# A change to a kernel

A Trainium2 kernel in raw Bass. Each change is traced through the code before it is run; then its result is given, and at the end why.

## The inputs

From the reference program:

~~~python
kernel_name = 'mk_flamingo_gated_d4_seqx_r8_027d01'
~~~

The reference program's inputs, by name, type and shape:

~~~text
x: float32 [32, 128, 128]
ctx_1024: float32 [32, 77, 128]
g_xattn: float32 [4]
g_ffn: float32 [4]
L0_xattn_Wq: float32 [128, 128]
L0_xattn_bq: float32 [128]
L0_xattn_Wk: float32 [128, 128]
L0_xattn_bk: float32 [128]
L0_xattn_Wv: float32 [128, 128]
L0_xattn_bv: float32 [128]
L0_xattn_Wo: float32 [128, 128]
L0_xattn_bo: float32 [128]
L0_ffn_router_w: float32 [8, 128]
L0_ffn_w1: float32 [8, 128, 512]
L0_ffn_w2: float32 [8, 512, 128]
L1_xattn_sim_alpha: float32 [1]
L1_xattn_sim_beta: float32 [1]
L1_ffn_router_w: float32 [8, 128]
L1_ffn_router_b: float32 [8]
L1_ffn_w1: float32 [8, 128, 512]
L1_ffn_b1: float32 [8, 512]
L1_ffn_w2: float32 [8, 512, 128]
L1_ffn_b2: float32 [8, 128]
L1_ffn_gamma: float32 [128]
L1_ffn_beta: float32 [128]
L2_xattn_Wq: float32 [128, 128]
L2_xattn_Wk: float32 [128, 128]
L2_xattn_Wv: float32 [128, 128]
L2_xattn_Wo: float32 [128, 128]
L2_ffn_m1: float32 [128, 64]
L2_ffn_m2: float32 [64, 8, 64]
L2_ffn_mb: float32 [8, 64]
L2_ffn_w1: float32 [128, 8, 64]
L2_ffn_w2: float32 [64, 8, 128]
L2_ffn_b2: float32 [128]
L3_xattn_gamma_media: float32 [128]
L3_xattn_beta_media: float32 [128]
L3_xattn_gamma_lat: float32 [128]
L3_xattn_beta_lat: float32 [128]
L3_xattn_Wq: float32 [128, 1024]
L3_xattn_bq: float32 [1024]
L3_xattn_Wkv: float32 [128, 2048]
L3_xattn_bkv: float32 [2048]
L3_xattn_Wo: float32 [1024, 128]
L3_xattn_bo: float32 [128]
L3_ffn_Wg: float32 [128, 8]
L3_ffn_Ws1: float32 [128, 256]
L3_ffn_Ws3: float32 [128, 256]
L3_ffn_Ws2: float32 [256, 128]
L3_ffn_We1: float32 [8, 128, 256]
L3_ffn_We3: float32 [8, 128, 256]
L3_ffn_We2: float32 [8, 256, 128]
~~~

## The kernel

This version passes the check below. Parts that the changes do not touch are left out, as marked.

~~~python
from contextlib import ExitStack
import concourse.bass as bass
from concourse import mybir
ALU = mybir.AluOpType
ACT = mybir.ActivationFunctionType
AX = mybir.AxisListType
F32 = mybir.dt.float32
BF16 = mybir.dt.bfloat16
F32R = mybir.dt.float32r
B = 32
S = 128
D = 128
KC = 77
HEADS = 16
DK = D // HEADS
HG = 4
NG = HEADS // HG
GB = 4
NGB = B // GB
GT = GB * S
E0, F0 = 8, 512
MX, MY, ML = 8, 64, 64
E3, F3 = 8, 256
H3 = 8
KV = KC + S
EPS = 1e-5
VPAD = D // HG + DK
DEPTH = 6
HALVES = 2
HBATCH = B // HALVES
TILE = 256
TILES = HBATCH * S * 2 // TILE + E0 - 1
SLOTS = TILES * TILE
PGROUPS = HBATCH // GB
SLOT_ROWS = 23
def wait(eng, sem, value):
    if isinstance(value, int) and value <= 0:
        return
    eng.wait_ge(sem, value)
def pipeline(eng, step, n=B, looped=None):
    looped = n - 2 if looped is None else looped
# ... lines 42 to 44 left out
    with eng.Fori(0, (looped - 2) // 2) as i:
        step(i * 2 + 2, 0, True, True, True)
        step(i * 2 + 3, 1, True, True, True)
    for i in range(looped, n - 2):
        step(i, i % 2, True, True, True)
# ... lines 50 to 62 stand in the diff
def row_of(ap):
    return ap.partition_broadcast(128)
def column_of(ap):
    return ap.rearrange("(p a) -> p a", a=1)
def allocate(nc, ctx):
    def sb(name, shape, dtype=F32):
        return ctx.enter_context(nc.sbuf_tensor(name, shape, dtype))
    m = Memory()
    m.x = sb("x_residual", [S, B, D])
    m.ctx = sb("context_rows", [KC, B, D])
    m.ctx_t = sb("context_transposed", [D, B * KC])
    m.moments = sb("x_moments", [S, B, 6])
    m.mean2 = sb("x_mean_doubled", [S, B])
    m.halves = sb("x_halves_difference", [S, B])
    m.var = sb("x_variance", [S, B])
# ... lines 78 to 83 stand in the diff
    m.one = sb("one", [128, 1])
    m.ident = sb("identity", [128, 128])
    m.ident_bf = sb("identity_bf16", [128, 128], BF16)
    m.group_mask = sb("head_in_group_mask", [128, HG])
    m.gate = sb("tanh_gates", [128, 8])
    m.down = sb("descending_count", [128, 128])
    m.earlier = sb("earlier_rows", [128, 128], BF16)
    m.all_ones = sb("all_ones", [128, 128], BF16)
# ... lines 92 to 94 left out
    m.scattered = {n: [ctx.enter_context(nc.semaphore(f"scattered_{h}_ffn{n}")) for h in range(HALVES)] for n in (0, 3)}
    m.gathered = {n: [ctx.enter_context(nc.semaphore(f"gathered_{k}_ffn{n}")) for k in range(4)] for n in (0, 3)}
    m.zeros = sb("zeros", [128, SLOT_ROWS, D])
    m.sorted_x = [nc.dram_tensor(f"sorted_x_{h}", (SLOTS, D), F32, kind="Internal").ap() for h in range(HALVES)]
    m.sorted_y = [nc.dram_tensor(f"sorted_y_{h}", (SLOTS, D), F32, kind="Internal").ap() for h in range(HALVES)]
    m.psum = ctx.enter_context(nc.psum_tensor("psum", [128, 8, 512], F32))
    m.wq0, m.wk0, m.wv0, m.wo0 = (sb(f"L0_w{c}", [D, D]) for c in "qkvo")
    m.wq2, m.wk2, m.wv2, m.wo2 = (sb(f"L2_w{c}_transposed", [D, D]) for c in "qkvo")
# ... lines 103 to 106 left out
    m.router_t = sb("L0_router_transposed", [D, E0])
# ... lines 108 to 139 left out
def prepare(nc, ctx, m, a):
    def sem(name):
        return ctx.enter_context(nc.semaphore(name))
# ... lines 143 to 148 left out
    m.scratch_cleared = sem("scratch_cleared")
# ... lines 150 to 154 left out
    with nc.Block() as block:
# ... lines 156 to 220 left out
        def _(pe):
# ... lines 222 to 233 left out
            nc.tensor.transpose(m.psum[:, 1, 0:E0], m.router_raw[:, :], m.ident[0:E0, 0:E0]).then_inc(tr_done, 1)
        @block.vector
        def _(dve):
            dve.wait_ge(ident_ready, 1)
            nc.vector.tensor_copy(m.ident_bf[:, :], m.ident[:, :]).then_inc(identb_ready, 1)
            nc.vector.tensor_reduce(m.group_mask[:, :], m.ident[:, :].rearrange("p (j h d) -> p h j d", h=HG, d=DK),
                                    AX.XY, ALU.add).then_inc(mask_ready, 1)
# ... lines 241 to 244 left out
            for b in range(B):
                dve.wait_ge(x_loaded[b * LOADS_X // B], 16)
                nc.vector.bn_stats(m.moments[:, b, :], m.x[:, b, :])
            dve.wait_ge(tanh_done, 1)
            nc.vector.tensor_scalar(m.row_bo0[:, :], m.row_bo0[:, :], m.gate[:, 0:1], None, ALU.mult).then_inc(gated, 1)
# ... lines 250 to 258 stand in the diff
    dve.wait_ge(parts_ready, before * 4 + 3)
# ... lines 260 to 282 stand in the diff
        xn = sb("xn", [S, 2, D])
        xt = sb("xt", [D, 2, S])
        qt = sb("qt", [D, 2, S])
        ktm = sb("kt_masked", [D, 2, HG, KC])
        vpad = sb("v_padded", [KC, 2, HEADS, VPAD])
        e = sb("exp_scores", [S, 2, HEADS, KC])
        negmax = sb("negated_max", [S, 2, n_rec], BF16)
        total = sb("softmax_sum", [S, 2, n_rec])
# ... lines 291 to 302 left out
        with nc.Block() as block:
            @block.gpsimd
            def _(pool):
                clear(pool)
                nc.gpsimd.memset(vpad[:, :, :, :], 0.0).then_inc(s["zeroed"], 1)
                def step(b, par, front, middle, back, tail):
                    if ahead(b, front):
                        wait(pool, s["v_in_psum"], b + 1)
                        nc.gpsimd.tensor_copy(cts[:, par, :], m.ctx_t[:, bass.ds((b + 2) * KC, KC)]).then_inc(s["ct_ready"], 1)
                    if front and layer == 0:
# ... lines 313 to 318 stand in the diff
                            heads = slice(g * HG, (g + 1) * HG)
                            rec = recip[:, par, :].unsqueeze(1) if over_heads else recip[:, par, heads].unsqueeze(2)
# ... lines 321 to 327 stand in the diff
                nc.scalar.activation(m.sd[:, :], m.var[:, :], ACT.Sqrt, bias=m.eps[:, 0:1]).then_inc(s["sd_ready"], 1)
                preload(nc, m, ACT.Exp)
                def copy_group(b, g):
                    wait(act, s["pt_in_psum"], (b - 1) * NG + g + 1)
                    wait(act, s["ot_in_psum"], b - 1)
                    nc.scalar.copy(pt[:, g * HG:(g + 1) * HG, :],
# ... lines 334 to 339 stand in the diff
                        if layer == 0:
                            nc.scalar.activation(ot[:, :], m.psum[:, 7, 0:S], ACT.Identity,
                                                 bias=m.bias_columns[:, 2:3]).then_inc(s["ot_ready"], 1)
                        else:
                            nc.scalar.copy(ot[:, :], m.psum[:, 7, 0:S]).then_inc(s["ot_ready"], 1)
                    if front:
                        wait(act, s["xt_in_psum"], b + 2)
                        wait(act, s["proj_in_psum"], b)
                        nc.scalar.copy(xt[:, nxt, :], m.psum[:, 6, 0:S]).then_inc(s["xt_ready"], 1)
# ... lines 349 to 351 left out
                    if middle:
                        wait(act, s["shifted"], b + 1)
                        wait(act, s["pt_in_psum"], (b - 1) * NG)
                        nc.scalar.activation(e[:, par, :, :].rearrange("p (j h) k -> p j (h k)", h=HG),
                                             m.psum[:, 0:NG, 0:HG * KC], ACT.Exp, scale=DK ** -0.5).then_inc(s["exp_ready"], 1)
                    if front:
                        wait(act, s["proj_in_psum"], b + 2)
                        wait(act, s["scores_done"], b)
                        if layer == 0:
                            nc.scalar.activation(qt[:, nxt, :], m.psum[:, 6, S:2 * S], ACT.Identity,
                                                 bias=m.bias_columns[:, 0:1]).then_inc(s["q_ready"], 1)
                        else:
                            nc.scalar.copy(qt[:, nxt, :], m.psum[:, 6, S:2 * S]).then_inc(s["q_ready"], 1)
                    if middle:
                        if isinstance(b, int) and b == 0:
                            act.wait_ge(s["zeroed"], 1)
                        wait(act, s["v_in_psum"], b + 1)
                        wait(act, s["ot_in_psum"], b - 1)
                        nc.scalar.copy(vpad[:, par, :, 0:DK], m.psum[0:KC, 6, 3 * S:4 * S].rearrange("p (h d) -> p h d", d=DK))\
# ... lines 371 to 384 stand in the diff
                        nc.vector.tensor_reduce(per_row(negmax, par), scores_view(), AX.XY if over_heads else AX.X,
                                                ALU.max, negate=True).then_inc(s["negmax_ready"], 1)
                    if tail:
                        wait(dve, s["y_done"], b - 1)
                        if layer == 0:
# ... lines 390 to 395 stand in the diff
                        nc.vector.tensor_copy(pt[:, 2 * HG:3 * HG, :], m.psum[0:KC, 4, :].rearrange("p (h s) -> p h s", s=S)).then_inc(pt_read[2], 1)
                    if front:
                        wait(dve, s["q_ready"], b + 2)
                        wait(dve, s["v_ready"], b + 1)
                        kin = m.psum[:, 6, 2 * S:2 * S + KC].unsqueeze(1).to_broadcast([D, HG, KC])
                        mask = m.group_mask[:, :].unsqueeze(2).to_broadcast([D, HG, KC])
                        nc.vector.scalar_tensor_tensor(ktm[:, nxt, :, :], kin, m.bias_columns[:, 1:2] if layer == 0 else 0.0,
                                                       mask, ALU.add, ALU.mult).then_inc(s["k_ready"], 1)
                    if ahead(b, front):
# ... lines 405 to 410 stand in the diff
                            wait(dve, s["sum_ready"], b)
                            nc.vector.tensor_tensor(partial[:, 0:8, :], e[:, par, 0:8, :], e[:, par, 8:16, :], ALU.add).then_inc(s["half_sums"], 1)
# ... lines 413 to 417 left out
                            nc.vector.tensor_tensor(total[:, par, :], partial[:, 12, :], partial[:, 13, :], ALU.add).then_inc(s["sum_ready"], 1)
                        else:
                            nc.vector.tensor_reduce(total[:, par, :], e[:, par, :, :], AX.X, ALU.add).then_inc(s["sum_ready"], 1)
                        wait(dve, s["sum_ready"], b + 1)
                        wait(dve, s["probs_ready"], (b - 1) * NG)
# ... lines 423 to 431 stand in the diff
                    if g >= 2:
# ... lines 433 to 438 stand in the diff
                    last.then_inc(s["pt_in_psum"], 1)
                def projections(b, par, nxt, front, middle):
# ... lines 441 to 448 left out
                    if front:
                        nc.tensor.matmul(m.psum[:, 6, S:2 * S], wq[:, :], xt[:, nxt, :], start=True, stop=True)
                        wait(pe, s["ct_ready"], b + 2)
                        nc.tensor.matmul(m.psum[:, 6, 2 * S:2 * S + KC], wk[:, :], cts[:, nxt, :], start=True, stop=True)\
# ... lines 453 to 458 stand in the diff
                        wait(pe, s["exp_ready"], b)
                        for j in range(NG):
                            rows = slice(32 * j, 32 * j + 32)
                            last = nc.tensor.matmul(m.psum[:, j, 0:HG * KC], qt[rows, par, :],
                                                    ktm[rows, par, :, :].rearrange("p h k -> p (h k)"), start=True, stop=True)
                        last.then_inc(s["scores_done"], 1)
                    if front:
# ... lines 466 to 468 left out
                        wait(pe, s["v_ready"], b)
# ... lines 470 to 475 stand in the diff
                    if back:
                        transposes(b, nxt, 0)
                        transposes(b, nxt, 1)
                    if middle:
                        wait(pe, s["negmax_ready"], b + 1)
                        for j in range(NG):
                            nm = negmax[:, par, :]
                            nm = nm.unsqueeze(1) if over_heads else nm[:, j * HG:(j + 1) * HG].unsqueeze(2)
                            last = nc.tensor.matmul(m.psum[:, j, 0:HG * KC].rearrange("p (h k) -> p h k", k=KC), m.ident_bf[:, :],
                                                    nm.to_broadcast([S, HG, KC]), start=False, stop=True, skip_group_check=True)
# ... lines 486 to 488 left out
                    if back:
                        transposes(b, nxt, 2)
                        transposes(b, nxt, 3)
# ... lines 492 to 497 stand in the diff
                            for h in range(HG):
                                for g in pair:
                                    at = (g * HG + h) * VPAD - h * DK
                                    lhs = vpad[:, nxt, :, :].rearrange("p h c -> p (h c)")[:, at:at + 32]
# ... lines 502 to 508 stand in the diff
            return ctx.enter_context(nc.sbuf_tensor(f"{name}_ffn{layer}", shape, dtype))
        self.layer = layer
        self.xn = sb("xn", [S, B, D])
        self.xts = sb("xt", [D, B * S if layer == 3 else 2 * GT])
        self.probs = sb("probs", [S, HALVES, HBATCH, E0])
        self.work, self.rec = sb("work", [S, HBATCH]), sb("weight_recip", [S, HBATCH])
        self.top = sb("top_probs", [S, 2, HBATCH])
        self.pick = sb("pick", [S, 2, HBATCH, E0])
        self.either = sb("picked_either", [S, HALVES, HBATCH * E0], BF16)
        self.total = sb("batch_totals", [S, E0, HBATCH])
        self.before = sb("before_in_batch", [S, E0, HBATCH])
        self.upto = sb("running_totals", [S, E0, HBATCH])
        self.count_i = sb("expert_tiles_int", [S, E0], mybir.dt.int32)
        self.count = sb("expert_tiles", [S, E0])
        self.first = sb("expert_first_tile", [S, E0])
        self.last = sb("expert_tiles_upto", [S, E0])
        self.rank = sb("slot_by_expert", [S, E0, HBATCH])
        self.product = sb("slot_products", [S, HBATCH, E0])
        self.slot_f = sb("slot_float", [S, 2, HBATCH])
        self.slot = sb("slot", [S, HALVES, 2, HBATCH], mybir.dt.uint32)
        self.weight = sb("expert_weight", [S, HALVES, 2, HBATCH])
        self.work_row = sb("tile_experts_passed", [1, TILES])
        self.passed = sb("tile_passed", [1, TILES, E0])
        self.expert = sb("tile_expert", [1, HALVES, TILES], mybir.dt.int32)
def pick_experts(nc, m, r, half, link, picked):
    p, wide = r.probs[:, half, :, :], [S, HBATCH, E0]
    def spread(t):
        return t.unsqueeze(2).to_broadcast(wide)
    down = m.down[:, 0:E0].unsqueeze(1).to_broadcast(wide)
    if r.layer == 0:
        link(nc.vector.tensor_reduce(r.work[:, :], p, AX.X, ALU.add))
        link(nc.vector.reciprocal(r.rec[:, :], r.work[:, :]))
        link(nc.vector.tensor_tensor(p, p, spread(r.rec[:, :]), ALU.mult))
    else:
        link(nc.vector.tensor_scalar(p, p, 1.0, None, ALU.add))
        link(nc.vector.reciprocal(p, p))
    for k in range(2):
        pk = r.pick[:, k, :, :]
        link(nc.vector.tensor_reduce(r.top[:, k, :], p, AX.X, ALU.max))
        link(nc.vector.tensor_tensor(pk, p, spread(r.top[:, k, :]), ALU.is_ge))
        link(nc.vector.tensor_tensor(pk, pk, down, ALU.mult))
        link(nc.vector.tensor_reduce(r.work[:, :], pk, AX.X, ALU.max))
        link(nc.vector.tensor_tensor(pk, pk, spread(r.work[:, :]), ALU.is_equal))
        if k == 0:
            link(nc.vector.scalar_tensor_tensor(p, pk, -4.0, p, ALU.mult, ALU.add))
    nc.vector.tensor_tensor(r.either[:, half, :].rearrange("p (b e) -> p b e", e=E0), r.pick[:, 0, :, :], r.pick[:, 1, :, :], ALU.add).then_inc(picked, 1)
def weigh_experts(nc, m, r, half, link):
    gate = m.gate[:, 4 + r.layer:5 + r.layer]
    link(nc.vector.scalar_tensor_tensor(r.work[:, :], r.top[:, 0, :], 1e-9 if r.layer == 0 else 0.0, r.top[:, 1, :], ALU.add, ALU.add))
    link(nc.vector.reciprocal(r.rec[:, :], r.work[:, :]))
    link(nc.vector.tensor_scalar(r.rec[:, :], r.rec[:, :], gate, 1.0 if r.layer == 0 else 1.0 / 3.0, ALU.mult, ALU.mult))
    link(nc.vector.tensor_tensor(r.weight[:, half, :, :], r.top[:, :, :], r.rec[:, :].unsqueeze(1).to_broadcast([S, 2, HBATCH]), ALU.mult))
def place_in_slots(nc, m, r, half, link, ranked):
    by_expert = [S, E0, HBATCH]
    link(nc.vector.tensor_tensor_scan(r.upto[:, :, :].rearrange("p e b -> p (e b)"), m.continues[:, :],
                                      r.total[:, :, :].rearrange("p e b -> p (e b)"), 0.0, ALU.mult, ALU.add))
    link(nc.vector.tensor_scalar(r.count_i[:, :], r.upto[:, :, HBATCH - 1], float(TILE - 1), None, ALU.add))
    link(nc.vector.tensor_scalar(r.count_i[:, :], r.count_i[:, :], TILE.bit_length() - 1, None, ALU.logical_shift_right))
    link(nc.vector.tensor_copy(r.count[:, :], r.count_i[:, :]))
    link(nc.vector.tensor_tensor_scan(r.last[:, :], m.ones8[:, :], r.count[:, :], 0.0, ALU.mult, ALU.add))
    link(nc.vector.tensor_tensor(r.first[:, :], r.last[:, :], r.count[:, :], ALU.subtract))
    link(nc.vector.tensor_tensor(r.upto[:, :, :], r.upto[:, :, :], r.total[:, :, :], ALU.subtract))
    link(nc.vector.scalar_tensor_tensor(r.rank[:, :, :], r.first[:, :].unsqueeze(2).to_broadcast(by_expert), float(TILE), r.upto[:, :, :],
                                        ALU.mult, ALU.add))
    link(nc.vector.tensor_tensor(r.rank[:, :, :], r.rank[:, :, :], r.before[:, :, :], ALU.add))
    for k in range(2):
        link(nc.vector.tensor_tensor(r.product[:, :, :], r.rank[:, :, :].rearrange("p e b -> p b e"), r.pick[:, k, :, :], ALU.mult))
        link(nc.vector.tensor_reduce(r.slot_f[:, k, :], r.product[:, :, :], AX.X, ALU.add))
    nc.vector.tensor_copy(r.slot[:, half, :, :], r.slot_f[:, :, :]).then_inc(ranked, 1)
def expert_of_tiles(nc, m, r, half, link, known):
    link(nc.vector.tensor_tensor(r.passed[:, :, :], m.tile_number[:, :].unsqueeze(2).to_broadcast([1, TILES, E0]),
                                 r.last[0:1, :].unsqueeze(1).to_broadcast([1, TILES, E0]), ALU.is_ge))
    link(nc.vector.tensor_reduce(r.work_row[:, :], r.passed[:, :, :], AX.X, ALU.add))
    nc.vector.tensor_scalar(r.expert[:, half, :], r.work_row[:, :], float(E0 - 1), None, ALU.min).then_inc(known, 1)
def sparse_experts(nc, m, sem, layer, r, router_t, packed, shared_weights, clear, out=None):
# ... lines 584 to 586 left out
    shared = shared_weights is not None
# ... lines 588 to 593 left out
    s = {n: sem(f"{n}_ffn{layer}") for n in names.split()}
    scattered, gathered = m.scattered[layer], m.gathered[layer]
    tile_loaded = [s[f"tile_loaded_{k}"] for k in range(DEPTH)]
    y_stored = [s[f"y_stored_{k}"] for k in range(2)]
    gate = m.gate[:, 4 + layer:5 + layer]
# ... lines 599 to 605 stand in the diff
            return ctx.enter_context(nc.sbuf_tensor(f"{name}_ffn{layer}", shape, dtype))
        xn, xts, probs, top, either, slot, weight, expert = r.xn, r.xts, r.probs, r.top, r.either, r.slot, r.weight, r.expert
# ... lines 608 to 610 left out
        silu = sb("silu", [128, 2, TILE]) if layer == 3 else None
# ... lines 612 to 626 left out
        with nc.Block() as block:
            @block.sync
            def _(sync):
# ... lines 630 to 634 left out
                def load(n):
                    k, half, j = n % DEPTH, n // TILES, n % TILES
                    if j == 0:
                        wait(sync, s["tiles_known"], half + 1 - PLACED)
# ... lines 639 to 641 left out
                    sync.dma_start(w[:, k, :], packed[bass.ds(e, 1)].rearrange("o p c -> p (o c)")).then_inc(tile_loaded[k], 16)
                    if j == 0:
                        sync.wait_ge(scattered[half], 16 * 2 * HBATCH)
# ... lines 645 to 648 left out
                if out is not None:
                    for g in range(NGB):
                        sync.wait_ge(s["combined"], (g + 1) * GB)
                        if shared:
                            sync.wait_ge(s["shared_added"], g + 1)
                        rows = slice(g * GB, (g + 1) * GB)
                        sync.dma_start(out[rows].rearrange("b s d -> s b d"), m.x[:, rows, :]).then_inc(s["stored"], 16)
                    sync.wait_ge(s["stored"], 16 * NGB)
# ... lines 657 to 663 stand in the diff
                        for k in range(2):
                            nc.gpsimd.indirect_dma_start(m.sorted_x[half][:, :], bass.IndirectOffsetOnAxis(slot[:, half, k, b:b + 1], 0),
                                                         xn[:, half * HBATCH + b, :], None).then_inc(scattered[half], 16)
                for half in range(HALVES):
# ... lines 668 to 670 left out
                    for b in range(HBATCH):
# ... lines 672 to 674 left out
                        for k in range(2):
                            nc.gpsimd.indirect_dma_start(yg[:, n % 4, k, :], None, m.sorted_y[half][:, :],
                                                         bass.IndirectOffsetOnAxis(slot[:, half, k, b:b + 1], 0)).then_inc(gathered[n % 4], 16)
            @block.scalar
            def _(act):
                act.wait_ge(s["var_ready"], 1)
                nc.scalar.activation(m.sd[:, :], m.var[:, :], ACT.Sqrt, bias=m.eps[:, 0:1]).then_inc(s["sd_ready"], 1)
                preload(nc, m, ACT.Exp)
                def exponent(half):
                    act.wait_ge(s["exp_wanted"], half + 1 - PLACED)
                    nc.scalar.activation(probs[:, half, :, :], probs[:, half, :, :], ACT.Exp,
# ... lines 686 to 693 stand in the diff
                        exponent(g // PGROUPS - 1)
                exponent(HALVES - 1)
                preload(nc, m, ACT.Gelu if layer == 0 else ACT.Silu)
# ... lines 697 to 728 left out
            def _(dve):
# ... lines 730 to 733 left out
                for g in range(FIRST_GROUP, NGB):
                    for t in range(GB):
                        at = g * GB + t
                        ins = nc.vector.tensor_scalar(xn[:, at, :], m.x[:, at, :], m.rstd[:, at:at + 1], m.shift[:, at:at + 1], ALU.mult, ALU.add)
                    ins.then_inc(s["xn_ready"], 1)
                count_links = [0]
                def link(ins):
                    count_links[0] += 1
                    ins.then_inc(s["link"], 1)
                    dve.wait_ge(s["link"], count_links[0])
                for half in range(PLACED, HALVES):
                    p = probs[:, half, :, :]
                    raw = logits_of(half).rearrange("p (b e) -> p b e", e=E0)
# ... lines 747 to 908 left out
    def link(ins):
        count[0] += 1
        assert count[0] <= length
        ins.then_inc(sem, 1)
        wait(eng, sem, done * length + count[0])
    return link
def competitive_attention(nc, m, sem, clear):
# ... lines 916 to 920 left out
    with ExitStack() as ctx:
        def sb(name, shape, dtype=F32):
            return ctx.enter_context(nc.sbuf_tensor(f"{name}_xattn1", shape, dtype))
        xn = sb("xn", [S, 2, GB, D])
# ... lines 925 to 935 left out
        with nc.Block() as block:
# ... lines 937 to 955 left out
            def _(act):
# ... lines 957 to 961 left out
                def step(g, par, front, middle, back):
                    nxt = 1 - par
                    if front:
                        wait(act, s["xt_in_psum"], g)
                        wait(act, s["xn_used"], g)
                        for t in range(GB):
                            at = (g + 1) * GB + t
                            ins = nc.scalar.activation(xn[:, nxt, t, :], m.x[:, at, :], ACT.Identity, scale=m.rstd[:, bass.ds(at, 1)],
                                                       bias=m.shift[:, bass.ds(at, 1)])
# ... lines 971 to 1075 left out
def dense_feed_forward(nc, m, sem, clear):
# ... lines 1077 to 1081 left out
    with ExitStack() as ctx:
        def sb(name, shape, dtype=F32):
            return ctx.enter_context(nc.sbuf_tensor(f"{name}_ffn1", shape, dtype))
        xn = sb("xn", [S, 2, GB, D])
# ... lines 1086 to 1091 left out
        mean2, halves, var, sd, rstd, shift = (sb(n, [S, GB]) for n in ("z_mean2", "z_halves", "z_var", "z_sd", "z_rstd", "z_shift"))
# ... lines 1093 to 1106 left out
                        nc.gpsimd.tensor_tensor(xv, xv, row_beta[:, :].unsqueeze(1).to_broadcast(wide), ALU.add).then_inc(s["moved"], 1)
# ... lines 1108 to 1221 left out
        def sb(name, shape, dtype=F32):
            return ctx.enter_context(nc.sbuf_tensor(f"{name}_ffn2", shape, dtype))
        xn = sb("xn", [S, 2, D])
# ... lines 1225 to 1228 left out
        top = sb("top_logit", [S, MX])
# ... lines 1230 to 1338 left out
                        nc.tensor.matmul(m.psum[:, 1 + par, :], low[:, par, :], m2[:, :], start=True, stop=True).then_inc(s["logits_in_psum"], 1)
# ... lines 1340 to 1353 left out
def latent_attention(nc, m, sem, r, clear):
# ... lines 1355 to 1364 left out
    with ExitStack() as ctx:
        def sb(name, shape, dtype=F32):
            return ctx.enter_context(nc.sbuf_tensor(f"{name}_xattn3", shape, dtype))
# ... lines 1368 to 1373 left out
        c_mean2, c_half, c_var, c_sd, c_rstd, c_shift = (sb(f"context_{n}", [KC, B]) for n in ("mean2", "half", "var", "sd", "rstd", "shift"))
        l_var, l_sd, l_scale, l_shift = (sb(f"latent_{n}", [S, B]) for n in ("var", "sd", "scale", "shift"))
# ... lines 1376 to 1383 left out
        total, recip = sb("softmax_sum", [S, 2, H3]), sb("softmax_recip", [S, 2, H3])
        ptc, ptl = sb("probs_t_context", [KC, H3 * S]), sb("probs_t_latents", [S, H3 * S])
        c = sb("heads_out", [D, H3, S])
        HB = 2
# ... lines 1388 to 1390 left out
        EARLY = HBATCH - GB
        ROUTE, LATE = EARLY + 1, HBATCH + 1
        TRANSPOSE_STEPS = (ROUTE + 2, ROUTE + 3, ROUTE + 4, LATE + 2)
        RANK = LATE + 3
        SCATTER = RANK + 2
        PER_STEP = 3
        scattered = m.scattered[3][0]
        def route_logits_at(b):
            return m.psum[:, 7, 384 + b * E0:384 + (b + 1) * E0]
        with nc.Block() as block:
# ... lines 1401 to 1431 left out
            def _(act):
# ... lines 1433 to 1446 left out
                def step(b, par, front, middle, back):
# ... lines 1448 to 1466 left out
                    if middle:
                        wait(act, s["pt_in_psum"], (b - 1) * 4)
                        wait(act, s["recip_ready"], b - 1)
                        for h in range(H3):
                            if h % HH == 0:
                                wait(act, s["shift_bias_ready"], b * 2 + h // HH + 1)
                            ins = nc.scalar.activation(e[:, par, h, :], m.psum[:, h // HB, (h % HB) * KV:(h % HB + 1) * KV], ACT.Exp,
# ... lines 1474 to 1480 left out
                    if isinstance(b, int) and b in (ROUTE, LATE):
                        lo, hi = (0, EARLY) if b == ROUTE else (EARLY, HBATCH)
# ... lines 1483 to 1488 left out
            def _(dve):
# ... lines 1490 to 1541 left out
                count_links = [0]
                def link(ins):
                    count_links[0] += 1
                    ins.then_inc(s["route_link"], 1)
                    dve.wait_ge(s["route_link"], count_links[0])
                def full(b, par, front, middle, back):
# ... lines 1548 to 1559 left out
                        nc.vector.tensor_copy(r.before[:, :, :], m.psum[:, 5, 0:HBATCH * E0].rearrange("p (b e) -> p e b", e=E0)).then_inc(s["route_counts_read"], 1)
# ... lines 1561 to 1568 left out
                    if at in (ROUTE + 1, LATE + 1):
                        lo, hi = (0, EARLY) if at == ROUTE + 1 else (EARLY, HBATCH)
                        rstd_of_x(nc, m, dve, s["route_sd"], s["route_rstd"], s["route_shift"], lo, hi, 0 if lo == 0 else 1)
                        for n in range(lo, hi):
                            ins = nc.vector.tensor_scalar(r.xn[:, n, :], m.x[:, n, :], m.rstd[:, n:n + 1], m.shift[:, n:n + 1], ALU.mult, ALU.add)
# ... lines 1574 to 1582 left out
                        expert_of_tiles(nc, m, r, 0, link, s["route_known"])
# ... lines 1584 to 1595 left out
                    if back:
# ... lines 1597 to 1601 left out
                        moved = nc.vector.bn_stats(m.moments[:, b - 1, :], m.x[:, b - 1, :])
# ... lines 1603 to 1607 left out
            def _(pe):
# ... lines 1609 to 1635 left out
                def route_logits(g):
# ... lines 1637 to 1715 left out
def store(nc, m, a, sem):
    stored = sem("stored")
# ... lines 1718 to 1722 left out
def program(nc, a, last_phase=99, first_phase=0):
    with ExitStack() as ctx:
        m = allocate(nc, ctx)
        previous = []
        def phase(build, *args, **more):
            held = []
            def sem(name):
                held.append(nc.alloc_semaphore(name))
                return held[-1]
            def clear(pool):
                for old in previous:
                    pool.sem_clear(old)
            build(nc, m, sem, *args, clear, **more)
            for old in previous:
# ... lines 1737 to 1753 stand in the diff
            with ExitStack() as held:
                r = Routing(nc, held, 3)
                phase(latent_attention, r)
                phase(sparse_experts, 3, r, m.wg3, a["L3_ffn_packed"], (a["L3_ffn_Ws1"], a["L3_ffn_Ws3"], a["L3_ffn_Ws2"]), out=a["out"])
        if last_phase < 8:
            store(nc, m, a, lambda n: ctx.enter_context(nc.semaphore(n)))
_OUTS = [((B, S, D), "float32")]
def kernel(**inputs):
# ... lines 1762 to 1774 left out
    for name in inputs:
        v = _np.ascontiguousarray(inputs[name])
        arrays[f"in_{name}_dram"] = v
        args[name] = nc.dram_tensor(f"in_{name}_dram", v.shape, _mybir.dt.from_np(v.dtype), kind="ExternalInput").ap()
    for i, (shape, dtype) in enumerate(_OUTS):
        args["out"] = nc.dram_tensor(f"out_{i}_dram", shape, _mybir.dt.from_np(_np.dtype(dtype)), kind="ExternalOutput").ap()
# ... lines 1781 to 1783 left out
~~~

## The check

Each version is built for the chip and then run in the instruction-level simulator with its race detector on. The run must end, and the outputs must be finite and agree with the reference within bounds. A version can fail by a data race, a semaphore race, a deadlock, NaN or inf, wrong values, a read of memory that it has not written, or a refusal by the build. The simulator fills memory that was never written with NaN and refuses most reads of bytes that still belong to an earlier tile. The race detector takes semaphore waits and drains, with what follows from them, as order. Queue order serves between TensorE's matmuls and transposes, except in the row-tile case below; on another engine it does not order a compute instruction's write after an earlier compute instruction's read, whatever the distance. It also counts as data races, when nothing orders them, two engines on one PSUM bank and 32-partition quadrant, reads included; two matmuls from different row tiles of one tiling mode into one bank and quadrant; and two Pool instructions in which different Q7 cores both read or both write the same 16 partitions, the cores being counted from each operand's start partition. A wait on an engine's compute instruction covers its earlier compute instructions. Most reads of SBUF or PSUM bytes last written under another tensor's name are refused, padding included.

## Change 1, to the kernel above

~~~diff
--- before.py
+++ after.py
@@ -50,13 +50,14 @@
     step(n - 2, 0, True, True, True)
     step(n - 1, 1, False, True, True)
     step(n, 0, False, False, True)
-def pipeline4(eng, step, n=B):
+def pipeline4(eng, step, n=B, looped=None):
+    looped = n - 2 if looped is None else looped
     for i in range(-1, 4):
         step(i, i % 2, True, i >= 0, i >= 1, i >= 2)
-    with eng.Fori(0, (n - 6) // 2) as i:
+    with eng.Fori(0, (looped - 4) // 2) as i:
         step(i * 2 + 4, 0, True, True, True, True)
         step(i * 2 + 5, 1, True, True, True, True)
-    for i in range(n - 2, n + 2):
+    for i in range(looped, n + 2):
         step(i, i % 2, i < n - 1, i < n, i <= n, True)
 class Memory:
     pass
@@ -78,6 +79,7 @@
     m.sd = sb("x_deviation", [S, B])
     m.rstd = sb("x_rstd", [S, B])
     m.shift = sb("x_shift", [S, B])
+    m.mean2_2, m.halves2, m.var2, m.sd2, m.rstd2, m.shift2 = (sb(f"x_second_{n}", [S, HBATCH]) for n in ("mean", "halves", "var", "sd", "rstd", "shift"))
     m.eps = sb("layernorm_eps", [128, 1])
     m.unused = sb("unused_outputs", [128, 32])
     m.unused_columns = iter(range(32))
@@ -250,9 +252,12 @@
 def preload(nc, m, func):
     column = next(m.unused_columns)
     nc.scalar.activation(m.unused[:, column:column + 1], m.one[:, 0:1], func)
-def variance_of_x(nc, m, dve, parts_ready, var_ready, lo=0, hi=B, before=0):
+def variance_of_x(nc, m, dve, parts_ready, var_ready, lo=0, hi=B, before=0, second=False):
     even_mean, even_m2, odd_mean, odd_m2 = (m.moments[:, lo:hi, c] for c in (1, 2, 4, 5))
-    mean2, halves, var = m.mean2[:, lo:hi], m.halves[:, lo:hi], m.var[:, lo:hi]
+    if second:
+        mean2, halves, var = m.mean2_2[:, lo:hi], m.halves2[:, lo:hi], m.var2[:, lo:hi]
+    else:
+        mean2, halves, var = m.mean2[:, lo:hi], m.halves[:, lo:hi], m.var[:, lo:hi]
     nc.vector.tensor_tensor(mean2, even_mean, odd_mean, ALU.add).then_inc(parts_ready, 1)
     nc.vector.tensor_tensor(halves, even_mean, odd_mean, ALU.subtract).then_inc(parts_ready, 1)
     nc.vector.tensor_tensor(var, even_m2, odd_m2, ALU.add).then_inc(parts_ready, 1)
@@ -260,23 +265,39 @@
     nc.vector.scalar_tensor_tensor(halves, halves, 0.25, halves, ALU.mult, ALU.mult).then_inc(parts_ready, 1)
     dve.wait_ge(parts_ready, before * 4 + 4)
     nc.vector.scalar_tensor_tensor(var, var, 1.0 / D, halves, ALU.mult, ALU.add).then_inc(var_ready, 1)
-def rstd_of_x(nc, m, dve, sd_ready, rstd_ready, shift_ready, lo=0, hi=B, before=0):
+def rstd_of_x(nc, m, dve, sd_ready, rstd_ready, shift_ready, lo=0, hi=B, before=0, second=False):
     dve.wait_ge(sd_ready, before + 1)
-    nc.vector.reciprocal(m.rstd[:, lo:hi], m.sd[:, lo:hi]).then_inc(rstd_ready, 1)
+    if second:
+        rstd, shift, mean2, sd = m.rstd2[:, lo:hi], m.shift2[:, lo:hi], m.mean2_2[:, lo:hi], m.sd2[:, lo:hi]
+    else:
+        rstd, shift, mean2, sd = m.rstd[:, lo:hi], m.shift[:, lo:hi], m.mean2[:, lo:hi], m.sd[:, lo:hi]
+    nc.vector.reciprocal(rstd, sd).then_inc(rstd_ready, 1)
     dve.wait_ge(rstd_ready, before + 1)
-    nc.vector.scalar_tensor_tensor(m.shift[:, lo:hi], m.mean2[:, lo:hi], -0.5, m.rstd[:, lo:hi], ALU.mult, ALU.mult).then_inc(shift_ready, 1)
+    nc.vector.scalar_tensor_tensor(shift, mean2, -0.5, rstd, ALU.mult, ALU.mult).then_inc(shift_ready, 1)
     dve.wait_ge(shift_ready, before + 1)
-def head_attention(nc, m, sem, layer, w, clear):
+def head_attention(nc, m, sem, layer, w, r, clear):
     over_heads = layer == 2
     wq, wk, wv, wo = w
     n_rec = KC if over_heads else HEADS
     names = ("sd_ready rstd_ready shift_ready xn_ready xt_in_psum xt_ready proj_in_psum q_ready k_ready "
              "parts_ready var_ready scores_done negmax_ready shifted exp_ready sum_ready recip_ready probs_ready pt_in_psum "
              "ct_ready half_sums v_in_psum ot_in_psum ot_ready v_ready y_done x_done bias_added zeroed "
-             "pt_read_0 pt_read_1 pt_read_2 pt_read_3")
+             "pt_read_0 pt_read_1 pt_read_2 pt_read_3 "
+             "route_moments route_parts route_var route_sd route_rstd route_shift route_xn route_xt_in_psum route_xts route_logits route_logits_read "
+             "route_exp_wanted route_exp route_link route_picked route_counted route_counts_read route_ranked route_known")
     s = {n: sem(f"{n}_{layer}") for n in names.split()}
     pt_read = [s[f"pt_read_{g}"] for g in range(NG)]
     gate = m.gate[:, layer:layer + 1]
+    routes = r is not None
+    EARLY = HBATCH - GB
+    ROUTE, LATE = EARLY + 2, HBATCH + 2
+    TRANSPOSE_STEPS = (ROUTE + 2, ROUTE + 3, ROUTE + 4, LATE + 1)
+    LOGITS_STEPS = tuple(t + 2 for t in TRANSPOSE_STEPS)
+    EXP = LOGITS_STEPS[-1]
+    PICK, PLACE = EXP + 1, EXP + 2
+    SCATTER = PLACE + 1
+    PER_STEP = 3
+    looped = EARLY if routes else B - 2
     with ExitStack() as ctx:
         def sb(name, shape, dtype=F32):
             return ctx.enter_context(nc.sbuf_tensor(f"{name}_{layer}", shape, dtype))
@@ -313,6 +334,13 @@
                         wait(pool, s["xn_ready"], b + 2)
                         nc.gpsimd.tensor_tensor(m.x[:, b + 1, :], m.x[:, b + 1, :], m.row_bo0[:, :],
                                                 ALU.add).then_inc(s["bias_added"], 1)
+                    if routes and isinstance(b, int) and b >= SCATTER:
+                        if b == SCATTER:
+                            pool.wait_ge(m.scratch_cleared, 16 * (HALVES * SLOTS // (128 * SLOT_ROWS)))
+                            pool.wait_ge(s["route_ranked"], 1)
+                        for pair in range((b - SCATTER) * PER_STEP, 2 * HBATCH if b == B + 1 else (b - SCATTER + 1) * PER_STEP):
+                            nc.gpsimd.indirect_dma_start(m.sorted_x[0][:, :], bass.IndirectOffsetOnAxis(r.slot[:, 0, pair % 2, pair // 2:pair // 2 + 1], 0),
+                                                         r.xn[:, pair // 2, :], None).then_inc(m.scattered[layer][0], 16)
                     if middle:
                         wait(pool, s["recip_ready"], b + 1)
                         for g in range(NG):
@@ -321,7 +349,7 @@
                             nc.gpsimd.tensor_tensor(e[:, par, heads, :], e[:, par, heads, :], rec.to_broadcast([S, HG, KC]),
                                                     ALU.mult).then_inc(s["probs_ready"], 1)
                 nc.gpsimd.tensor_copy(cts[:, 0, :], m.ctx_t[:, 0:KC]).then_inc(s["ct_ready"], 1)
-                pipeline4(pool, step)
+                pipeline4(pool, step, looped=looped)
             @block.scalar
             def _(act):
                 act.wait_ge(s["var_ready"], 1)
@@ -334,6 +362,12 @@
                                    m.psum[0:KC, 4 + g % 2, :].rearrange("p (h s) -> p h s", s=S)).then_inc(pt_read[g], 1)
                 def step(b, par, front, middle, back, tail):
                     nxt = 1 - par
+                    at = b if routes and isinstance(b, int) else None
+                    if at is not None and at - 1 in TRANSPOSE_STEPS:
+                        g = TRANSPOSE_STEPS.index(at - 1)
+                        act.wait_ge(s["route_xt_in_psum"], g + 1)
+                        wait(act, s["route_logits"], g - 1)
+                        nc.scalar.copy(r.xts[:, g % 2 * GT:(g % 2 + 1) * GT], m.psum[:, 4, :]).then_inc(s["route_xts"], 1)
                     if tail:
                         wait(act, s["ot_in_psum"], b - 1)
                         wait(act, s["y_done"], b - 2)
@@ -371,14 +405,28 @@
                             .then_inc(s["v_ready"], 1)
                     if back:
                         copy_group(b, 3)
-                pipeline4(act, step)
+                    if at in (ROUTE, LATE):
+                        lo, hi = (0, EARLY) if at == ROUTE else (EARLY, HBATCH)
+                        act.wait_ge(s["route_var"], 1 if at == ROUTE else 2)
+                        nc.scalar.activation(m.sd2[:, lo:hi], m.var2[:, lo:hi], ACT.Sqrt, bias=m.eps[:, 0:1]).then_inc(s["route_sd"], 1)
+                        preload(nc, m, ACT.Exp)
+                    if at == EXP:
+                        act.wait_ge(s["route_exp_wanted"], 1)
+                        nc.scalar.activation(r.probs[:, 0, :, :], r.probs[:, 0, :, :], ACT.Exp).then_inc(s["route_exp"], 1)
+                pipeline4(act, step, looped=looped)
                 preload(nc, m, ACT.Sqrt)
             @block.vector
             def _(dve):
                 variance_of_x(nc, m, dve, s["parts_ready"], s["var_ready"])
                 rstd_of_x(nc, m, dve, s["sd_ready"], s["rstd_ready"], s["shift_ready"])
+                count_links = [0]
+                def link(ins):
+                    count_links[0] += 1
+                    ins.then_inc(s["route_link"], 1)
+                    dve.wait_ge(s["route_link"], count_links[0])
                 def step(b, par, front, middle, back, tail):
                     nxt = 1 - par
+                    at = b if routes and isinstance(b, int) else None
                     if middle:
                         wait(dve, s["scores_done"], b + 1)
                         wait(dve, s["shifted"], b - 1)
@@ -390,6 +438,17 @@
                             wait(dve, s["bias_added"], b - 1)
                         nc.vector.scalar_tensor_tensor(m.x[:, b - 2, :], m.psum[:, 7, S:2 * S], gate, m.x[:, b - 2, :],
                                                        ALU.mult, ALU.add).then_inc(s["x_done"], 1)
+                    if at == EXP:
+                        dve.wait_ge(s["route_logits"], PGROUPS)
+                        raw = m.psum[:, 7, 256:256 + HBATCH * E0].rearrange("p (b e) -> p b e", e=E0)
+                        link(nc.vector.tensor_reduce(r.top[:, 0, :], raw, AX.X, ALU.max))
+                        nc.vector.tensor_tensor(r.probs[:, 0, :, :], raw, r.top[:, 0, :].unsqueeze(2).to_broadcast([S, HBATCH, E0]),
+                                                ALU.subtract).then_inc(s["route_exp_wanted"], 1)
+                    if at == PLACE:
+                        dve.wait_ge(s["route_counted"], 1)
+                        nc.vector.tensor_copy(r.before[:, :, :], m.psum[:, 7, 256:256 + HBATCH * E0].rearrange("p (b e) -> p e b", e=E0)).then_inc(s["route_counts_read"], 1)
+                        nc.vector.tensor_copy(r.total[:, :, :], m.psum[:, 7, 256 + HBATCH * E0:256 + 2 * HBATCH * E0].rearrange("p (b e) -> p e b", e=E0))\
+                            .then_inc(s["route_counts_read"], 1)
                     if back:
                         wait(dve, s["pt_in_psum"], (b - 1) * NG + 3)
                         wait(dve, s["ot_in_psum"], b - 1)
@@ -405,6 +464,25 @@
                         wait(dve, s["xt_in_psum"], b + 1)
                         nc.vector.tensor_scalar(xn[:, par, :], m.x[:, b + 2, :], m.rstd[:, bass.ds(b + 2, 1)],
                                                 m.shift[:, bass.ds(b + 2, 1)], ALU.mult, ALU.add).then_inc(s["xn_ready"], 1)
+                    if at in (ROUTE, LATE):
+                        lo, hi = (0, EARLY) if at == ROUTE else (EARLY, HBATCH)
+                        dve.wait_ge(s["route_moments"], 1 if at == ROUTE else 2)
+                        variance_of_x(nc, m, dve, s["route_parts"], s["route_var"], lo, hi, 0 if at == ROUTE else 1, True)
+                    if at in (ROUTE + 1, LATE + 1):
+                        lo, hi = (0, EARLY) if at == ROUTE + 1 else (EARLY, HBATCH)
+                        rstd_of_x(nc, m, dve, s["route_sd"], s["route_rstd"], s["route_shift"], lo, hi, 0 if lo == 0 else 1, True)
+                        for n in range(lo, hi):
+                            ins = nc.vector.tensor_scalar(r.xn[:, n, :], m.x[:, n, :], m.rstd2[:, n:n + 1], m.shift2[:, n:n + 1], ALU.mult, ALU.add)
+                        ins.then_inc(s["route_xn"], 1)
+                    if at == PICK:
+                        dve.wait_ge(s["route_exp"], 1)
+                        pick_experts(nc, m, r, 0, link, s["route_picked"])
+                    if at == PLACE:
+                        dve.wait_ge(s["route_counts_read"], 2)
+                        place_in_slots(nc, m, r, 0, link, s["route_ranked"])
+                    if at == PLACE + 1:
+                        weigh_experts(nc, m, r, 0, link)
+                        expert_of_tiles(nc, m, r, 0, link, s["route_known"])
                     if middle:
                         wait(dve, s["exp_ready"], b + 1)
                         if over_heads:
@@ -423,9 +501,11 @@
                         nc.vector.reciprocal(recip[:, par, :], total[:, par, :]).then_inc(s["recip_ready"], 1)
                     if tail:
                         wait(dve, s["x_done"], b - 1)
-                        nc.vector.bn_stats(m.moments[:, b - 2, :], m.x[:, b - 2, :])
+                        moved = nc.vector.bn_stats(m.moments[:, b - 2, :], m.x[:, b - 2, :])
+                        if at in (ROUTE - 1, LATE - 1):
+                            moved.then_inc(s["route_moments"], 1)
                 nc.vector.tensor_scalar(xn[:, 0, :], m.x[:, 0, :], m.rstd[:, 0:1], m.shift[:, 0:1], ALU.mult, ALU.add).then_inc(s["xn_ready"], 1)
-                pipeline4(dve, step)
+                pipeline4(dve, step, looped=looped)
             @block.tensor
             def _(pe):
                 def transposes(b, nxt, g):
@@ -433,6 +513,8 @@
                         wait(pe, pt_read[g - 2], b)
                     else:
                         wait(pe, pt_read[g + 2], b - 1)
+                    if g == 0 and routes and isinstance(b, int) and b - 1 in TRANSPOSE_STEPS:
+                        pe.wait_ge(s["route_xts"], TRANSPOSE_STEPS.index(b - 1) + 1)
                     wait(pe, s["probs_ready"], (b - 1) * NG + g + 1)
                     for h in range(HG):
                         last = nc.tensor.transpose(m.psum[0:KC, 4 + g % 2, h * S:(h + 1) * S], e[:, nxt, g * HG + h, :], m.ident[:, :])
@@ -453,6 +535,7 @@
                             .then_inc(s["proj_in_psum"], 1)
                 def step(b, par, front, middle, back, tail):
                     nxt = 1 - par
+                    at = b if routes and isinstance(b, int) else None
                     if middle:
                         wait(pe, s["q_ready"], b + 1)
                         wait(pe, s["k_ready"], b + 1)
@@ -470,6 +553,18 @@
                         nc.tensor.transpose(m.psum[:, 6, 0:S], xn[:, nxt, :], m.ident[:, :]).then_inc(s["xt_in_psum"], 1)
                     if tail:
                         wait(pe, s["ot_ready"], b - 1)
+                        if at in LOGITS_STEPS:
+                            g = LOGITS_STEPS.index(at)
+                            pe.wait_ge(s["route_xts"], g + 1)
+                            for t in range(GB):
+                                mm = nc.tensor.matmul(m.psum[:, 7, 256 + (g * GB + t) * E0:256 + (g * GB + t + 1) * E0],
+                                                      r.xts[:, g % 2 * GT + t * S:g % 2 * GT + (t + 1) * S], m.router_t[:, :], start=True, stop=True)
+                            mm.then_inc(s["route_logits"], 1)
+                        if at == PLACE:
+                            pe.wait_ge(s["route_picked"], 1)
+                            nc.tensor.matmul(m.psum[:, 7, 256:256 + HBATCH * E0], m.earlier[:, :], r.either[:, 0, :], start=True, stop=True)
+                            nc.tensor.matmul(m.psum[:, 7, 256 + HBATCH * E0:256 + 2 * HBATCH * E0], m.all_ones[:, :], r.either[:, 0, :], start=True, stop=True)\
+                                .then_inc(s["route_counted"], 1)
                         nc.tensor.matmul(m.psum[:, 7, S:2 * S], ot[:, :], wo[:, :], start=True, stop=True).then_inc(s["y_done"], 1)
                     if over_heads:
                         projections(b, par, nxt, front, middle)
@@ -492,6 +587,10 @@
                         wait(pe, s["v_ready"], b)
                         wait(pe, s["x_done"], b - 1)
                         wait(pe, s["ot_ready"], b - 1)
+                        if at == EXP:
+                            pe.wait_ge(s["route_exp_wanted"], 1)
+                        if at == PLACE:
+                            pe.wait_ge(s["route_counts_read"], 2)
                         for pair in ((0, 1), (2, 3)):
                             for g in pair:
                                 wait(pe, pt_read[g], b)
@@ -502,7 +601,14 @@
                                     last = nc.tensor.matmul(m.psum[32 * g:32 * g + 32, 7, 0:S], lhs, pt[:, g * HG + h, :],
                                                             start=(h == 0), stop=(h == HG - 1), skip_group_check=True)
                         last.then_inc(s["ot_in_psum"], 1)
-                pipeline4(pe, step)
+                    if at in TRANSPOSE_STEPS:
+                        g = TRANSPOSE_STEPS.index(at)
+                        pe.wait_ge(s["route_xn"], 1 if g < PGROUPS - 1 else 2)
+                        wait(pe, pt_read[2], b)
+                        for t in range(GB):
+                            mm = nc.tensor.transpose(m.psum[:, 4, t * S:(t + 1) * S], r.xn[:, g * GB + t, :], m.ident[:, :])
+                        mm.then_inc(s["route_xt_in_psum"], 1)
+                pipeline4(pe, step, looped=looped)
 class Routing:
     def __init__(self, nc, ctx, layer):
         def sb(name, shape, dtype=F32):
@@ -599,7 +705,7 @@
     LOADS = 2
     NTILES = HALVES * TILES
     LAG = 4
-    PLACED = 1 if layer == 3 else 0
+    PLACED = 1
     FIRST_GROUP = PLACED * PGROUPS
     with ExitStack() as ctx:
         def sb(name, shape, dtype=F32):
@@ -657,7 +763,6 @@
             @block.gpsimd
             def _(pool):
                 clear(pool)
-                pool.wait_ge(m.scratch_cleared, 16 * (HALVES * SLOTS // (128 * SLOT_ROWS)))
                 for half in range(PLACED, HALVES):
                     pool.wait_ge(s["ranked"], half + 1 - PLACED)
                     for b in range(HBATCH):
@@ -686,8 +791,8 @@
                                          scale=1.0 if layer == 0 else -1.0).then_inc(s["exp_ready"], 1)
                 for g in range(FIRST_GROUP, NGB):
                     act.wait_ge(s["xt_in_psum"], g + 1 - FIRST_GROUP)
-                    if g >= 2 and not shared:
-                        act.wait_ge(s["logits_in_psum"], g - 1)
+                    if g - FIRST_GROUP >= 2 and not shared:
+                        act.wait_ge(s["logits_in_psum"], g - 1 - FIRST_GROUP)
                     at = g if shared else g % 2
                     nc.scalar.copy(xts[:, at * GT:(at + 1) * GT], m.psum[:, 6 + g % 2, :]).then_inc(s["xts_ready"], 1)
                     if g % PGROUPS == 0 and g > FIRST_GROUP:
@@ -1737,17 +1842,17 @@
                 nc.release_semaphore(old)
             previous[:] = held
         prepare(nc, ctx, m, a)
-        if first_phase < 1 <= last_phase:
-            phase(head_attention, 0, (m.wq0, m.wk0, m.wv0, m.wo0))
         if first_phase < 2 <= last_phase:
             with ExitStack() as held:
-                phase(sparse_experts, 0, Routing(nc, held, 0), m.router_t, a["L0_ffn_packed"], None)
+                r = Routing(nc, held, 0)
+                phase(head_attention, 0, (m.wq0, m.wk0, m.wv0, m.wo0), r)
+                phase(sparse_experts, 0, r, m.router_t, a["L0_ffn_packed"], None)
         if first_phase < 3 <= last_phase:
             phase(competitive_attention)
         if first_phase < 4 <= last_phase:
             phase(dense_feed_forward)
         if first_phase < 5 <= last_phase:
-            phase(head_attention, 2, (m.wq2, m.wk2, m.wv2, m.wo2))
+            phase(head_attention, 2, (m.wq2, m.wk2, m.wv2, m.wo2), None)
         if first_phase < 6 <= last_phase:
             phase(controller_feed_forward)
         if first_phase < 7 <= last_phase:
~~~

### Trace

1. The diff by hunk.
- `pipeline4` gains `looped`.
- `allocate` adds six [S,16] tensors (`mean2_2` to `shift2`), 384 bytes per partition.
- `variance_of_x` and `rstd_of_x` gain `second`.
- `head_attention` gains `r`, 19 `route_*` semaphores and step constants.
- Pool adds scatters of half 0 from `r.xn`.
- ACT adds bank 4 to `r.xts` copies, a Sqrt and an Exp.
- DVE adds the LayerNorm, expert picking, placing and weighing, with reads of bank 7 columns 256 to 511.
- PE adds transposes into bank 4, and logits and counts into bank 7.
- `sparse_experts` sets `PLACED = 1` for both layers, drops the `scratch_cleared` wait and shifts one ACT wait.
- `program` shares one `Routing` between attention 0 and its FFN.

2. Loop numbers. With routes, EARLY=12, ROUTE=14, LATE=18, transposes are at 16, 17, 18, 19, logits at 18 to 21, EXP=21, PICK=22, PLACE=23 and SCATTER=24. `looped`=12 gives python steps -1..3, four Fori trips for steps 4..11, then 12..33. Layer 2 has `looped`=30, (30-4)//2=13 trips, which is the old (32-6)//2. Every special step is therefore an int step run exactly once, and inside Fori `at` is None.

3. Are moments complete when variance reads them? At step 13 `bn_stats` writes index 11 and increments `route_moments`; step 14 waits 1 and uses 0:12. Step 17 writes index 15; step 18 waits 2 and uses 12:16. `before=1` gives parts waits 7 and 8, matching four increments per call. ACT waits `route_var` 1 or 2, writes `sd2`, and DVE waits `route_sd` in steps 15 and 19. The `second` set keeps `m.rstd`, which attention still reads for b+2, untouched.

4. Is `m.x` final for `r.xn`? Step 19 reads x[12..15]; the tail of step 18 waited `x_done` 17, covering x[0..16]. The Pool bias add touches x[b+1] only. The scalars are covered by `dve.wait_ge(shift_ready, before + 1)`.

5. Bank 4. At the end of step 16 PE waits `pt_read[2]` 16, so DVE's group 2 read is finished; group 0, read by ACT, was finished before group 2 could be written. ACT copies at the start of step 17 after `route_xt_in_psum` 1. The next PE write, `transposes(17, nxt, 0)`, waits `route_xts` 1. Step 20 likewise waits 4. No two engines meet in bank 4.

6. `r.xts` slots. g=2 at step 19 overwrites slot 0 after `route_logits` 1, produced in step 18; g=3 at step 20 waits 2, produced in step 19. PE at 18 waits `route_xts` 1 and at 21 waits 4. The buffer is 2*GT=1024 columns, and the last slice ends at 1024.

7. Does step 19 form a cycle? PE's final transposes wait `route_xn` 2, from the middle of DVE step 19. DVE needs `route_sd` 2 from the end of ACT step 18, which needs `route_var` 2 from DVE step 18. ACT step 18 also needs PE's step 17 transposes and the pt groups of step 18, all issued earlier by PE. Every edge goes backward in time, so nothing blocks.

8. Bank 7 at the logits. PE first waits `ot_ready` b-1, so ACT has read the previous ot. The preceding ot matmuls waited `x_done` b-2 in this numbering (step b-1's `x_done`), so DVE has read y. PE is alone there. Columns run 256 to 383. `start=True` clears written-bits over the bank, as the Trainium skill's PSUM page warns; the ot accumulation of the previous step is already closed and the next begins with its own start, so no partial sum is lost.

9. Bank 7 at EXP. PE in step 21 issues logits g=3, then y. DVE first waits `y_done` 20, which is that y, then reads y, then raw. PE's next bank 7 write is ot, guarded by `pe.wait_ge(s["route_exp_wanted"], 1)`. ACT reads bank 7 again only after `ot_in_psum` 21. The conflict is excluded on both sides.

10. Bank 7 at PLACE. PE waits `route_picked`, writes counts to 256:384 and 384:512, then y. DVE reads after `y_done` 22 and `route_counted`; ot waits `route_counts_read` 2. The counts overwrite logits that DVE read before `route_exp_wanted`, itself before `route_picked`. DVE takes only one PSUM tensor in each instruction, and outputs are SBUF.

11. DVE hazards inside routing. `r.top` is read by the unlinked subtract, then rewritten in `pick_experts`: does anything order this? `dve.wait_ge(s["route_exp"], 1)` does, because ACT's Exp waited `route_exp_wanted`. The unlinked `either` write only reads `pick`, which is not written again in this phase. The final `slot` and `expert` writes feed Pool by `route_ranked` and the next phase. `r.before` and `r.total` are waited on by `route_counts_read` 2. The `work`, `rec` and `rank` chains are linked.

12. Scatters. Pool at 24 waits 16*(2*5888//2944)=64 and `route_ranked` 1, which also covers the earlier `r.xn` writes. Step 24 does pairs 0..2, step 32 does 24..26, and step 33 does 27..31: 32 DMAs of 16 make 512. Sync waits `16 * 2 * HBATCH`=512 on the persistent `m.scattered[0][0]`. The FFN writes `xn` only from group 4, so in-flight DMAs reading half 0 are safe.

13. The removed `scratch_cleared` wait: Pool now meets it in attention 0, before any scatter of either half; later Pool scatters inherit it.

14. FFN with `PLACED=1`. `load(0)` waits 0, skipped; half 1 waits 1. ACT goes over g=4..7: g=6 waits `logits_in_psum` 1 and g=7 waits 2, right for counts starting at group 4 and two slots. `exponent(1)` waits `exp_wanted` 1. The full-width Sqrt reads `m.var` behind this phase's own `act.wait_ge(s["var_ready"], 1)`. The PE code and most of the DVE code of this phase are left out; nothing printed shows a base that disagrees.

15. First writers. `r.probs`, `r.either`, `r.slot`, `r.weight`, `r.expert` of half 0 are written under the same `Routing` names which the FFN reads. The writers of `m.continues`, `m.ones8`, `m.tile_number`, `m.earlier` are in left-out lines, so their order before attention is not visible; the FFN read them one phase later.

16. Resources. `Routing(0)` is about 28 KB beside attention's roughly 30 KB; a total cannot be formed from the printed lines. Semaphores in attention grow from 33 to 52 per call, with the previous phase's still held; their total cannot be summed either. `unused_columns` gets two more draws of 32.

17. Signature and early exits. `build(nc, m, sem, *args, clear)` matches `(layer, w, r, clear)`, and layer 2 passes None.

18. Weighing. No fault follows from the printed lines. The riskiest new access is DVE's read of bank 7 in steps 21 and 23 next to PE's ot matmuls, closed by `pe.wait_ge(s["route_exp_wanted"], 1)` and `pe.wait_ge(s["route_counts_read"], 2)`. What remains is hidden FFN code for the unshared path and the unseen resource totals. The forecast is a pass.

Verdict before the run: it passes the check (chance of passing: 80 in 100).

### Result

The version deadlocked.

~~~text
DeadlockException: Deadlock detected!
simulate(): machine quiescent with 22 timeline(s) still parked — deadlock:
  core 0 I-1667: parked on SemWait { wait: SyncWait { sync_type: semaphore, id: 156, ant_name: Some("y_done_0"), wait_mode: sem_ge_imm, wait_value: Some(16), wait_reg: None }, receive_overhead_ns: 11 }
  core 0 I-2874: parked on SemWait { wait: SyncWait { sync_type: semaphore, id: 154, ant_name: Some("ot_ready_0"), wait_mode: sem_ge_imm, wait_value: Some(16), wait_reg: None }, receive_overhead_ns: 29 }
  core 0 I-4025: parked on SemWait { wait: SyncWait { sync_type: semaphore, id: 97, ant_name: Some("barrier_Pool_Activation_PE_DVE_SP_release"), wait_mode: sem_ge_imm, wait_value: Some(1), wait_reg: None }, receive_overhead_ns: 0 }
  core 0 I-430: parked on SemWait { wait: SyncWait { sync_type: semaphore, id: 152, ant_name: Some("v_in_psum_0"), wait_mode: sem_ge_imm, wait_value: Some(18), wait_reg: None }, receive_overhead_ns: 35 }
[cut]
~~~

## Trying a fix

The message shows three engines in step 17: DVE waits `y_done_0` 16, PE `ot_ready_0` 16, Pool `v_in_psum_0` 18. I-4025 waits at a barrier, and the rest is cut. `ot_ready` 16 comes from ACT step 17, which first waits `route_xt_in_psum` 1. PE never issues those transposes. Its `step` sets `at = b`, but the ot loop added to that same function's scope runs `at = (g * HG + h) * VPAD - h * DK`. With VPAD=40 it ends at 15*40-24=576, so the later `if at in TRANSPOSE_STEPS:` is false in steps 16 to 19. The change set this off by naming its step number `at` and testing it after that loop. The repair must keep the step number intact; renaming the loop's offset does so for every test. No other printed step reassigns `at`.

~~~diff
--- before.py
+++ after.py
@@ -597,6 +597,6 @@
                             for h in range(HG):
                                 for g in pair:
-                                    at = (g * HG + h) * VPAD - h * DK
-                                    lhs = vpad[:, nxt, :, :].rearrange("p h c -> p (h c)")[:, at:at + 32]
+                                    offset = (g * HG + h) * VPAD - h * DK
+                                    lhs = vpad[:, nxt, :, :].rearrange("p h c -> p (h c)")[:, offset:offset + 32]
                                     last = nc.tensor.matmul(m.psum[32 * g:32 * g + 32, 7, 0:S], lhs, pt[:, g * HG + h, :],
                                                             start=(h == 0), stop=(h == HG - 1), skip_group_check=True)
~~~

With `offset` in the loop, `at` stays 16 to 19 and PE emits the four groups of transposes, so ACT gets `route_xt_in_psum` 1 to 4 and `ot_ready` goes on. The waits on banks 4 and 7 and the two `r.xts` slots match on paper. The new risk is everything the deadlock hid: picking, placing, the scatters, and the left-out FFN lines with `PLACED = 1`. A pass is likelier than not. Chance of passing: 77 in 100.

The patched version passed the check.

The run confirms that the slip was the fault behind the deadlock; the patched version was not run on a chip. The patch cures it: renaming the offset lets PE emit the four groups of transposes, adds no wait and gives up nothing of the change. Renaming the step number instead would serve too. The try calls it "the ot loop added to that same function's scope", but the loop is older; what the change added around that name is the step number and its tests.

## Why change 1 failed

The rule is Python's name binding, seen in the code itself: a name assigned twice in one function holds the later value at every test after it. Before the change the PE `step` never read `at` as a step number, so the name was free for the loop's offset. A chip would hang too, since the program contains no instruction that raises the semaphore.

The trace in hindsight. Step 2 went wrong in its last words, "inside Fori `at` is None": on PE the name holds the loop's offset after the ot loop, inside Fori and outside it. The step established which values `b` takes, but not that `at` still equals `b` at each test. Steps 5, 6 and 7 then relied on it. Step 5 has ACT copy "at the start of step 17 after `route_xt_in_psum` 1", step 6 counts `route_xts` values that are never produced, and step 7 concludes "nothing blocks" from increments whose instructions are not in the program. Step 18 is false as well where it says "No fault follows from the printed lines": the rebinding and the late test are both printed.

No step visited the unchanged line `at = (g * HG + h) * VPAD - h * DK`, printed in the kernel text between two hunks. Reading the PE `step` from the new assignment down to its last test would have met it.

The tests at LOGITS_STEPS, EXP and PLACE stand before the loop and still see the step number. The recount of semaphores (33 to 52) and of scatters (27 pairs, then 5, for 512) holds.

To carry over. When a change introduces a local name into a long function and tests it late, read every unchanged line between the assignment and each test for a rebinding. Confirm that the guarded branch that feeds a semaphore really emits its instruction before counting its increments.
